# A change to a kernel

A Trainium2 kernel in raw Bass. Each change is traced through the code before it is run; then its result is given, and at the end why.

## The inputs

From the reference program:

~~~python
kernel_name = 'mk_flamingo_gated_d1_seqx_r8_75d11d'
~~~

The reference program's inputs, by name, type and shape:

~~~text
x: float32 [4, 512, 128]
ctx_1024: float32 [4, 77, 128]
mask_BxS2_bk0: bool [4, 77]
g_xattn: float32 [1]
g_ffn: float32 [1]
L0_xattn_W_Q: float32 [128, 128]
L0_xattn_b_Q: float32 [128]
L0_xattn_W_K: float32 [128, 128]
L0_xattn_b_K: float32 [128]
L0_xattn_W_V: float32 [128, 128]
L0_xattn_b_V: float32 [128]
L0_xattn_W_O: float32 [128, 128]
L0_xattn_b_O: float32 [128]
L0_ffn_Wr: float32 [128, 8]
L0_ffn_Wg: float32 [8, 128, 64]
L0_ffn_Wu: float32 [8, 128, 64]
L0_ffn_Wd: float32 [8, 64, 128]
L0_ffn_Sg: float32 [128, 128]
L0_ffn_Su: float32 [128, 128]
L0_ffn_Sd: float32 [128, 128]
L0_ffn_expert_bias: float32 [8]
~~~

## The kernel

This version passes the check below. Parts that the changes do not touch are left out, as marked.

~~~python
from contextlib import ExitStack
import concourse.bass as bass
from concourse import mybir
F32 = mybir.dt.float32
F32R = mybir.dt.float32r
U8 = mybir.dt.uint8
ALU = mybir.AluOpType
ACT = mybir.ActivationFunctionType
AX = mybir.AxisListType
P = 128
B = 4
S = 512
D = 128
NT = S // P
H = 16
DH = D // H
LK = 77
G = 4
HG = H // G
GR = HG * DH
TERMS = 3
KR = TERMS * GR
MR = 2 * H
GK = HG * LK
HALF = 2 * GK
NC = 5
CH = 2 * NC
GS = 436
E = 8
RR = 4 * E
FE = 64
# ... lines 32 to 34 left out
QB = 3
# ... lines 36 to 41 left out
MAXJ = [(0, 6), (6, 12), (12, 16)]
def chunk_rows(c):
    return min(P, HALF - P * c)
def kx_parts(half, c):
    parts = []
    if P * c < GK:
        parts.append((2 * half, 2 * half * GS + P * c))
    if P * c + chunk_rows(c) > GK:
        parts.append((2 * half + 1, 2 * half * GS + P + P * c))
    return parts
STEP = {
# ... lines 53 to 76 stand in the diff
        order += [("mx", b, n) for b, n in max_due(step)]
        for stage in ("mt", "k"):
            order += [(stage, b) for b in due(stage, step)]
        order += [("vr", b, i) for b, i in repeats_due(step)]
        order += [("rt", b) for b in due("rt", step)]
    return order
# ... lines 83 to 86 left out
def build(nc, x, ctx, mask, mask_t, g_att, g_ffn, w_q, b_q, b_qx, w_k, b_k, w_v, b_v, w_o, b_o,
          w_r, w_g, w_u, w_d, s_g, s_u, s_d, e_bias, out):
    with ExitStack() as stack:
# ... lines 90 to 95 left out
        X = sb("X", [P, B, NT, D])
        XR = sb("XR", [P, B, NT, D])
        CTX = sb("CTX", [LK, B, D])
        MASK8 = sb("MASK8", [LK, B, LK], U8); MASKT = sb("MASKT", [LK, B], U8)
        WQ = sb("WQ", [D, D]); WK = sb("WK", [D, D]); WV = sb("WV", [D, D]); WO = sb("WO", [D, D])
        BQ = sb("BQ", [D, 1]); BV = sb("BV", [D, 1]); BO = sb("BO", [P, D])
        BK = sb("BK", [KR, G]); BQX = sb("BQX", [KR, G])
# ... lines 103 to 106 left out
        ID = sb("ID", [P, P])
# ... lines 108 to 113 left out
        SEL = sb("SEL", [LK, 3, LK])
        VER = sb("VER", [P, NC, B])
        BD = sb("BD", [P, NC, H // 2, DH])
        MK = sb("MK", [KR, HG])
        MI = sb("MI", [P, H])
        TILE = sb("TILE", [P, NT])
        SELE0 = sb("SELE0", [P, E])
        SELE = sb("SELE", [P, E, FE], F32R)
# ... lines 122 to 124 left out
        INV = sb("INV", [LK, B, LK]); RV = sb("RV", [LK, B])
        NV = sb("NV", [LK, B]); NV1 = sb("NV1", [LK, B]); RNV = sb("RNV", [LK, B])
        VC = sb("VC", [LK, B]); ALLM = sb("ALLM", [LK, B]); VE = sb("VE", [LK, B])
        AI = sb("AI", [LK, B, 2, LK])
        CTK = sb("CTK", [D, B, LK]); CTV = sb("CTV", [D, B, 3 * LK])
        ST1 = sb("ST1", [P, B, NT, 6]); MV1 = sb("MV1", [P, B, NT, 2])
        VE1 = sb("VE1", [P, B, NT]); RS1 = sb("RS1", [P, B, NT])
# ... lines 132 to 135 left out
        KX = sb("KX", [KR + MR, QB, G * GS], F32R)
        VBD = sb("VBD", [P, QB, NC, 2, P])
        MX = sb("MX", [P, B, NT, H])
# ... lines 139 to 159 left out
        sring = [ps("sring0"), ps("sring1")]
        acc = [ps("acc0"), ps("acc1")]
        pre = ps("pre")
        post = ps("post")
        rw_bank, y_bank = acc[0], [pre, acc[1]]
        d_x = [sem(f"d_x{b}") for b in range(B)]
        d_mask = sem("d_mask"); d_ctx = sem("d_ctx"); d_att = sem("d_att"); d_ffn = sem("d_ffn")
        d_wq = sem("d_wq"); d_wk = sem("d_wk"); d_wv = sem("d_wv"); d_gate = sem("d_gate"); d_bq = sem("d_bq"); d_bq1 = sem("d_bq1")
        d_bk = sem("d_bk")
# ... lines 169 to 172 left out
        const_ready = sem("const_ready")
        xb_ready = sem("xb_ready"); rs1_ready = sem("rs1_ready"); rs2_ready = sem("rs2_ready")
        ex_ready = sem("ex_ready"); wffn_ready = sem("wffn_ready")
        dve = sem("dve")
        prep = sem("prep")
        var1_ready = sem("var1_ready"); xn_ready = sem("xn_ready"); ql_ready = sem("ql_ready")
        ct_ready = sem("ct_ready"); cv_ready = sem("cv_ready"); ks_ready = sem("ks_ready"); ver_ready = sem("ver_ready"); den_ready = sem("den_ready")
        mhl_ready = sem("mhl_ready")
        bias_ready = sem("bias_ready")
        drained = sem("drained")
# ... lines 183 to 186 left out
        wqx_ready = sem("wqx_ready"); q0h_ready = sem("q0h_ready"); q0l_ready = sem("q0l_ready")
        ct_done = sem("ct_done"); q0_done = sem("q0_done")
        tanh_ready = sem("tanh_ready"); ind_ready = sem("ind_ready"); m0_ready = sem("m0_ready")
        xnt_ready = sem("xnt_ready"); qh_ready = sem("qh_ready"); kx_ready = sem("kx_ready")
        exp_ready = sem("exp_ready"); ln_ready = sem("ln_ready"); rd_ready = sem("rd_ready")
        x2h_ready = sem("x2h_ready"); silu_ready = sem("silu_ready")
        filled = sem("filled")
        t1_done = sem("t1_done"); q_done = sem("q_done"); bo_done = sem("bo_done")
        s_done = sem("s_done"); pv_done = sem("pv_done");
# ... lines 196 to 203 stand in the diff
            return ap.rearrange("b (p t) d -> b p t d", t=NT)[b]
        def col(ap):
            return ap.rearrange("(p o) -> p o", o=1)
        def on_all(ap, n):
            return ap.rearrange("(o k) -> o k", o=1).to_broadcast([n, ap.shape[0]])
# ... lines 209 to 217 stand in the diff
            sp.dma_start(X[:, 2], tok(x, 2)).then_inc(d_x[2], 16)
            sp.dma_start(X[:, 3], tok(x, 3)).then_inc(d_x[3], 16)
            def send_q(b):
                if b >= QB:
                    sp.wait_ge(s_done, CH * (b - QB + 1))
                sp.wait_ge(qh_ready, b)
                for term, src in enumerate((QH, QH, QL)):
                    if src is QL:
                        sp.wait_ge(ql_ready, b)
                    for g in range(G):
# ... lines 228 to 230 left out
            def send_max(b):
                if b >= QB:
                    sp.wait_ge(s_done, CH * (b - QB + 1))
                sp.wait_ge(drained, DRAIN[("mt", b)] + 1)
                for t in range(NT):
                    sp.dma_start(QX[KR:KR + MR, b % QB, :, P * t:P * t + P].bitcast(F32),
                                 MT[MR * t:MR * t + MR, b % 2].bitcast(F32).unsqueeze(1).to_broadcast([MR, G, P])).then_inc(d_m[b], 16)
            sp.dma_start(WGU[:, 0, 0:EC * P].rearrange("d (e f) -> d e f", e=E), w_g.rearrange("e d f -> d e f")).then_inc(d_ffn, 16)
            sp.dma_start(WGU[:, 1, 0:EC * P].rearrange("d (e f) -> d e f", e=E), w_u.rearrange("e d f -> d e f")).then_inc(d_ffn, 16)
            sp.dma_start(WGU[:, 0, EC * P:], s_g).then_inc(d_ffn, 16)
            sp.dma_start(WGU[:, 1, EC * P:], s_u).then_inc(d_ffn, 16)
            sp.dma_start(WD[:, 0:EC, :], w_d.rearrange("(c e) f d -> (e f) c d", c=EC)).then_inc(d_ffn, 16)
# ... lines 243 to 250 left out
            for b in range(B - 1):
                sp.wait_ge(out_ready, b + 1)
                sp.dma_start(tok(out, b), OUT[:, b % 2]).then_inc(d_out[b], 16)
            for half in range(2):
                tiles = slice(NT // 2 * half, NT // 2 * (half + 1))
                sp.wait_ge(out_ready, B + half)
                sp.dma_start(tok(out, B - 1)[:, tiles], OUT[:, (B - 1) % 2, tiles]).then_inc(d_out[B - 1], 16)
            for b in range(B):
                sp.wait_ge(d_out[b], 32 if b == B - 1 else 16)
        @block.gpsimd
        def _(pool):
            steps = [0]
            def step(ins):
                steps[0] += 1
                ins.then_inc(pool_step, 1)
                pool.wait_ge(pool_step, steps[0])
            step(pool.memset(ID[:], 0.0))
            pool.affine_select(out=ID[:], in_=ID[:], compare_op=ALU.not_equal, fill=1.0, base=0,
                               pattern=[[-1, P]], channel_multiplier=1).then_inc(const_ready, 1)
# ... lines 270 to 291 stand in the diff
            pool.dma_start(BV[:], col(b_v)).then_inc(d_att, 16)
            pool.dma_start(BO[:], on_all(b_o, P)).then_inc(d_att, 16)
            pool.dma_start(EB[:], on_all(e_bias, P)).then_inc(d_att, 16)
            for e in range(E):
                last = pool.memset(RANK[:, e:e + 1], float(E - e))
# ... lines 297 to 302 stand in the diff
                pool.tensor_tensor(XR[:, b], X[:, b], BIAS[:].unsqueeze(1).to_broadcast([P, NT, D]), ALU.add).then_inc(xb_ready, 1)
            def denominators(b):
                if b == 0:
                    pool.wait_ge(ver_ready, 1)
                if b >= QB:
                    pool.wait_ge(pv_done, CH * (b - QB + 1))
                pool.tensor_tensor(VBD[:, b % QB].rearrange("p c a (t n) -> p c (a t) n", t=2)[:, :, 1:3], BD[:].rearrange("p c h d -> p c (h d)").unsqueeze(2).to_broadcast([P, NC, 2, D // 2]),
                                   VER[:, :, b:b + 1].unsqueeze(3).to_broadcast([P, NC, 2, D // 2]), ALU.mult).then_inc(den_ready, 1)
            pool.wait_ge(d_ffn, 16 * 7)
            pool.tensor_copy(WGUH[:], WGU[:]).then_inc(wffn_ready, 1)
            pool.tensor_copy(WRX[:, 0], WR[:]).then_inc(wffn_ready, 1)
            pool.wait_ge(wffn_ready, 2)
            pool.tensor_tensor(WRX[:, 1], WR[:], WRX[:, 0].bitcast(F32), ALU.subtract).then_inc(wffn_ready, 1)
# ... lines 316 to 334 stand in the diff
                    pool.wait_ge(var2_ready, b + 1)
                    rstd(MV2, VE2, RS2, b, rs2_ready)
                for b in due("pick", now):
                    pool.wait_ge(dm_ready, b + 1)
                    pool.tensor_tensor(EX[:, b], EULER[:], DM[:, b], ALU.pow).then_inc(ex_ready, 1)
# ... lines 340 to 345 stand in the diff
                act.dma_start(BQX[GR * term:GR * term + GR, :], b_qx).then_inc(d_bq, 16)
            def repeated(wx, w):
                return act.activation(wx, w[:].rearrange("p (g r) -> p g r", g=G).unsqueeze(2).to_broadcast([D, G, TERMS, GR]), ACT.Copy)
            act.wait_ge(d_wq, 16)
            repeated(WQX, WQ).then_inc(wqx_ready, 1)
            act.wait_ge(d_wk, 16)
            repeated(WKX[:], WK).then_inc(wqx_ready, 1)
            def xnt(b):
                act.wait_ge(t1_done, b + 1)
                if b == 2:
                    act.wait_ge(q0_done, G)
                if b == 3:
                    act.wait_ge(q_done, 1)
                act.activation(XNT[:, b % 2], pre[:], ACT.Copy).then_inc(xnt_ready, 1)
            def qh(b):
                act.wait_ge(q_done, b)
# ... lines 362 to 375 stand in the diff
                act.activation(QX[0:KR, 0, g], Q0_BANK[g][0:KR, :], ACT.Identity, bias=BQX[:, g:g + 1]).then_inc(q0h_ready, 1)
            def indicator(s):
                act.activation(KX[KR:KR + MR, s].rearrange("p (g c) -> p g c", g=G)[:, :, 0:GK]
                               .rearrange("p g (h k) -> p g h k", h=HG),
                               MI[KR:KR + MR, :].rearrange("p (g h) -> p g h", g=G).unsqueeze(3).to_broadcast([MR, G, HG, LK]),
                               ACT.Copy).then_inc(ind_ready, 1)
            def kx(b, heads=range(HG)):
                act.wait_ge(ks_ready, b + 1)
                if b >= QB:
                    act.wait_ge(s_done, CH * (b - QB + 1))
                for h in heads:
                    act.activation(KX[0:KR, b % QB].rearrange("p (g c) -> p g c", g=G)[:, :, LK * h:LK * h + LK],
                                   KS[:, b % 2].bitcast(F32), ACT.Copy, scale=MK[:, h:h + 1]).then_inc(kx_ready, 1)
            def exp(n):
# ... lines 390 to 393 left out
                act.activation(PROB[0:rows, n % PR], sring[n % 2][0:rows, :], ACT.Exp, scale=DH ** -0.5).then_inc(exp_ready, 1)
            def inverse(b, half):
                n = 2 * b + half
                num, den = (slice(0, 64), slice(64, P)) if half == 0 else (slice(64, P), slice(0, 64))
                act.wait_ge(pv_done, NC * (n + 1))
                act.activation(LD[num], acc[n % 2][den, :], ACT.Ln).then_inc(ln_ready, 1)
                act.wait_ge(ln_ready, n + 1)
                if n >= 2:
                    act.wait_ge(at_ready, n - 1)
                act.activation(RD[num], LD[num], ACT.Exp, scale=-1.0).then_inc(rd_ready, 1)
# ... lines 404 to 435 stand in the diff
                    act.wait_ge(drained, DRAIN[("up", n - 2)] + 1)
                act.activation(SL[:, n % 2], sring[n % 2][:], ACT.Silu).then_inc(silu_ready, 1)
            for now in range(CHUNKS + FFN):
                if now < CHUNKS:
                    exp(now)
                else:
                    silu(now - CHUNKS)
                for half in range(2):
                    for b in due(f"inverse{half}", now):
                        inverse(b, half)
                for b in due("xnt", now):
# ... lines 447 to 452 stand in the diff
                for b in due("x2h", now):
                    x2h(b)
        @block.vector
        def _(v):
            steps = [0]
            def step(ins):
                steps[0] += 1
                ins.then_inc(dve, 1)
                v.wait_ge(dve, steps[0])
            def mark(ins):
                steps[0] += 1
                ins.then_inc(dve, 1)
                return steps[0]
# ... lines 466 to 474 left out
            def ln1_stats(b):
                v.wait_ge(d_x[b], 16)
                stats(X, ST1, MV1, b, var1_ready)
            def ln1_apply(b):
                v.wait_ge(rs1_ready, b + 1)
                if b >= 2:
                    v.wait_ge(t1_done, b - 1)
                for t in range(NT):
                    v.tensor_scalar(XN[:, b % 2, t], X[:, b, t], MV1[:, b, t, 0:1], RS1[:, b, t:t + 1],
                                    ALU.subtract, ALU.mult).then_inc(xn_ready, 1)
# ... lines 485 to 490 left out
            def first_queries(g):
                lo = slice(2 * GR, KR)
                v.wait_ge(q0h_ready, g + 1)
                v.scalar_tensor_tensor(QX[lo, 0, g], Q0_BANK[g][lo, :], BQX[lo, g:g + 1], QX[lo, 0, g].bitcast(F32),
                                       ALU.add, ALU.subtract).then_inc(q0l_ready, 1)
# ... lines 496 to 498 left out
            def keys_k(b):
                bank = full(("k", b))
                v.tensor_tensor(KF[:, b % 2], bank[0:KR, 0:GK].rearrange("p (g k) -> p g k", g=G),
                                BK[:].unsqueeze(2).to_broadcast([KR, G, LK]), ALU.add).then_inc(drained, 1)
                v.wait_ge(drained, DRAIN[("k", b)] + 1)
                if b >= 2:
                    v.wait_ge(kx_ready, HG * (b - 1))
                step(v.tensor_copy(KS[:, b % 2], KF[:, b % 2]))
                lo = slice(GR, 2 * GR)
                v.tensor_tensor(KS[lo, b % 2], KF[lo, b % 2], KS[lo, b % 2].bitcast(F32), ALU.subtract).then_inc(ks_ready, 1)
            def keys_vr(b, i):
                bank = full(("vr", b, i))
                first, last = 4 * i, min(4 * i + 4, NC)
                if i == 0 and b >= QB:
                    v.wait_ge(pv_done, CH * (b - QB + 1))
                v.tensor_tensor(VBD[:, b % QB, first:last].rearrange("p c a (t n) -> p c (a t) n", t=2)[:, :, 0:4:3],
                                bank[:, 0:(last - first) * D].rearrange("p (c a n) -> p c a n", a=2, n=D // 2),
                                BD[:, first:last].rearrange("p c h d -> p c (h d)").unsqueeze(2).to_broadcast([P, last - first, 2, D // 2]),
# ... lines 517 to 524 stand in the diff
                hl = MHL[:, b].rearrange("p t g m r -> p (t g) m r")
                step(v.tensor_scalar(hl[:, :, 0, :], mx, -1.0, None, ALU.mult))
                v.scalar_tensor_tensor(hl[:, :, 1, :], mx, -1.0, hl[:, :, 0, :].bitcast(F32), ALU.mult, ALU.subtract).then_inc(mhl_ready, 1)
            def max_rows(b):
                bank = full(("mt", b))
                if b == 3:
                    v.wait_ge(d_m[1], 16 * NT)
                v.tensor_copy(MT[:, b % 2], bank[:, 0:P]).then_inc(drained, 1)
            def first_rows():
                bank = full(("mt", 0))
# ... lines 535 to 538 left out
                last.then_inc(drained, 1)
            def routing_rows(b):
                v.tensor_tensor(RWT[:, b].rearrange("p (t n) -> p t n", t=NT), full(("rt", b))[:, 0:P].unsqueeze(1).to_broadcast([P, NT, P]),
                                TILE[:].unsqueeze(2).to_broadcast([P, NT, P]), ALU.mult).then_inc(drained, 1)
# ... lines 543 to 549 left out
            def last_normalise(part):
                n = 2 * B - 1
                num, den, toks = slice(64, P), slice(0, 64), slice(S // 2 * part, S // 2 * (part + 1))
# ... lines 553 to 590 left out
            def first_pick(b):
                v.wait_ge(lg_ready, b + 1)
                v.wait_ge(const_ready, CONST_RANK)
# ... lines 594 to 599 left out
            def route_weights(b):
# ... lines 601 to 604 left out
                mark(v.tensor_tensor(RA[:, b], OH[:, b, 0], over_experts(W1[:, b]), ALU.mult))
                step(v.tensor_tensor(RB[:, b], OH[:, b, 1], over_experts(W2[:, b]), ALU.mult))
                step(v.tensor_tensor(RW[:, b], RA[:, b], RB[:, b], ALU.add))
                if b == 0:
                    v.wait_ge(const_ready, CONST_RHL)
                step(v.tensor_copy(RHL[:, b, :, 0:E], RW[:, b]))
                v.tensor_tensor(RHL[:, b, :, E:2 * E], RW[:, b], RHL[:, b, :, 0:E].bitcast(F32), ALU.subtract).then_inc(rhl_ready, 1)
            def finish_rows(b):
                v.wait_ge(y_done, b + 1)
                if b >= 2:
# ... lines 615 to 642 stand in the diff
                v.wait_ge(dve, mark_a)
                for b in range(b0, b1):
                    last = v.scalar_tensor_tensor(AI[:, b, 0], INV[:, b], RV[:, b:b + 1], AI[:, b, 0], ALU.mult, ALU.add)
# ... lines 646 to 667 stand in the diff
                bank = full(("up", n))
                if n < HR:
                    v.wait_ge(pv_done, CHUNKS - HR + n + 1)
# ... lines 671 to 675 left out
                if n == FFN - 1:
                    for at in (slice(0, S // 2), slice(S // 2, S)):
                        v.tensor_tensor(HID[:, n % HR, at], SL[:, n % 2, at], bank[:, at], ALU.mult).then_inc(last_hidden, 1)
                elif c == FC - 1:
                    v.tensor_tensor(HID[:, n % HR], SL[:, n % 2], bank[:], ALU.mult).then_inc(drained, 1)
                else:
                    v.wait_ge(rw_done, EC * b + c + 1)
                    v.tensor_tensor(AR[:, n % 2], SL[:, n % 2], rw_bank[:], ALU.mult).then_inc(ar_ready, 1)
                    v.wait_ge(ar_ready, EC * b + c + 1)
                    v.tensor_tensor(HID[:, n % HR], AR[:, n % 2], bank[:], ALU.mult).then_inc(drained, 1)
            for now in range(CHUNKS + FFN):
                if now >= CHUNKS:
                    hidden(now - CHUNKS)
                for half in range(2):
                    for b in due(f"normalise{half}", now):
                        normalise(b, half)
                for part in due("last_normalise", now):
                    last_normalise(part)
                for b, n in max_due(now):
                    maximum(b, n)
                for b in due("split_max", now):
# ... lines 697 to 702 stand in the diff
                    v.tensor_scalar(WOG[:], WO[:], TG[:, 0:1], None, ALU.mult).then_inc(prep, 1)
                    v.tensor_copy(BVB[:], BV[:].to_broadcast([D, P])).then_inc(prep, 1)
                for _ in due("bias", now):
                    v.wait_ge(bo_done, 1)
                    v.scalar_tensor_tensor(BIAS[:], BO[:], TG[:, 0:1], post[:, 0:D], ALU.mult, ALU.add).then_inc(bias_ready, 1)
                for b in due("mt", now):
                    max_rows(b)
                for b in due("k", now):
                    keys_k(b)
# ... lines 712 to 736 left out
            for half in range(2):
                v.wait_ge(y_done, B + half)
                tiles = slice(NT // 2 * half, NT // 2 * (half + 1))
                v.tensor_tensor(OUT[:, (B - 1) % 2, tiles], (y_bank[(B - 1) % 2], post)[half][:].rearrange("p (t d) -> p t d", t=NT)[:, tiles],
                                XR[:, B - 1, tiles], ALU.add).then_inc(out_ready, 1)
        @block.tensor
        def _(pe):
            def drained_bank(use):
                n = DRAIN[use]
# ... lines 746 to 765 stand in the diff
                    at = 2 * LK * (b - 2 * pair)
                    last = pe.matmul(post[:, at:at + 2 * LK], CTX[:, b], AI[:, b].rearrange("p a k -> p (a k)"), start=True, stop=True)
                if pair == 1:
                    for c in range(NC):
                        at = P * c % LK
                        last = pe.matmul(post[:, 4 * LK + B * c:4 * LK + B * c + B], SEL[:].rearrange("p a k -> p (a k)")[:, at:at + P], VE[:],
                                         start=True, stop=True)
                last.then_inc(ct_done, 1)
            def first_queries(g):
# ... lines 775 to 781 stand in the diff
                last.then_inc(filled, 1)
            def keys_vr(b, i):
                bank = drained_bank(("vr", b, i))
                pe.wait_ge(cv_ready, b // 2 + 1)
                for c in range(4 * i, min(4 * i + 4, NC)):
                    at = P * c % LK
                    last = pe.matmul(bank[:, D * (c - 4 * i):D * (c - 4 * i + 1)], CTV[:, b, at:at + P], WV[:], start=True, stop=True)
# ... lines 789 to 796 stand in the diff
                    at = GS * g + LK * (h - HG * g)
                    last = pe.matmul(bank[:, LK * (h - h0):LK * (end - h0)], QX[0:KR, b % QB, g, P * t:P * t + P],
                                     KX[0:KR, b % QB, at:at + LK * (end - h)], start=True, stop=True)
                    h = end
                last.then_inc(filled, 1)
            def max_rows(b):
                bank = drained_bank(("mt", b))
                pe.wait_ge(mhl_ready, b + 1)
                pe.transpose(bank[:, 0:P], MHL[:, b].rearrange("p t g m r -> p (t g m r)").bitcast(F32), ID[:]).then_inc(filled, 1)
# ... lines 806 to 831 left out
            def project(b):
# ... lines 833 to 842 left out
            def logits(b):
# ... lines 844 to 846 left out
                for t in range(NT):
                    toks = slice(P * t, P * t + P)
                    at = 2 * E * t
# ... lines 850 to 852 left out
            def routing_rows(b):
                pe.wait_ge(rhl_ready, b + 1)
                bank = drained_bank(("rt", b))
                pe.transpose(bank[:, 0:P], RHL[:, b].rearrange("p t r -> p (t r)").bitcast(F32), ID[:]).then_inc(filled, 1)
            def split_product(bank, w, c, b, done):
                at = slice(P * c, P * c + P)
# ... lines 859 to 861 left out
            def gate_up(n):
# ... lines 863 to 869 left out
                if c < EC:
# ... lines 871 to 876 left out
                    pe.matmul(rw_bank[:], SELE[:, 2 * c:2 * c + 2].rearrange("p e f -> p (e f)"), RWT[:, b], start=True, stop=True).then_inc(rw_done, 1)
            def down(n):
                b, k = n // FC, n % FC
                b, c = ffn_chunk(n)
                bank = y_bank[b % 2]
                if n < FFN - 1:
                    pe.wait_ge(drained, DRAIN[("up", n)] + 1)
# ... lines 884 to 892 left out
                for t in range(NT):
                    if n == FFN - 1 and t % (NT // 2) == 0:
                        pe.wait_ge(last_hidden, t // (NT // 2) + 1)
                    if b == B - 1 and t == NT // 2:
                        bank = post
                    last = pe.matmul(bank[:, D * t:D * t + D], HID[:, n % HR, P * t:P * t + P], WDG[:, c],
                                     start=(k == 0 and t in first), stop=(k == FC - 1 and t in final), skip_group_check=True)
                    if n == FFN - 1 and t == NT // 2 - 1:
# ... lines 901 to 931 stand in the diff
                    if now % CH == 0:
                        pe.wait_ge(ind_ready, min(now // CH + 1, QB))
                        if now > 0:
# ... lines 935 to 940 left out
                for b, n in max_due(now):
                    if n == 0:
                        pe.wait_ge(kx_ready, HG * (b + 1))
                        pe.wait_ge(d_q[b], 16 * TERMS * G)
# ... lines 945 to 949 left out
                for _ in due("bo", now):
                    pe.wait_ge(prep, PREP_BVB)
                    pe.wait_ge(ver_ready, 1)
                    pe.matmul(post[:, 0:D], BVB[:], WOG[:], start=True, stop=True).then_inc(bo_done, 1)
# ... lines 954 to 996 left out
~~~

## The check

Each version is built for the chip and then run in the instruction-level simulator with its race detector on. The run must end, and the outputs must be finite and agree with the reference within bounds. A version can fail by a data race, a semaphore race, a deadlock, NaN or inf, wrong values, a read of memory that it has not written, or a refusal by the build. The simulator fills memory that was never written with NaN and refuses most reads of bytes that still belong to an earlier tile. The race detector takes semaphore waits and drains, with what follows from them, as order. Queue order serves between TensorE's matmuls and transposes, except in the row-tile case below; on another engine it does not order a compute instruction's write after an earlier compute instruction's read, whatever the distance. It also counts as data races, when nothing orders them, two engines on one PSUM bank and 32-partition quadrant, reads included; two matmuls from different row tiles of one tiling mode into one bank and quadrant; and two Pool instructions in which different Q7 cores both read or both write the same 16 partitions, the cores being counted from each operand's start partition. A wait on an engine's compute instruction covers its earlier compute instructions. Most reads of SBUF or PSUM bytes last written under another tensor's name are refused, padding included.

## Change 1, to the kernel above

~~~diff
--- before.py
+++ after.py
@@ -53,24 +53,26 @@
     "ln1_stats": [None, None, 0, 6], "ln1_apply": [None, None, 1, 8],
     "t1": [None, None, 2, 12], "xnt": [None, None, 1, 12], "q": [None, None, 3, 14],
     "qh": [None, None, 2, 12], "ql": [None, None, 4, 14],
-    "k": [None, None, 4, 14], "kx": [None, None, 4, 14], "vr": [1, 5, 8, 16], "den": [None, None, None, 16],
-    "mx": [None, 0, 9, 20], "split_max": [None, 6, 16, 26], "mt": [None, 7, 17, 27],
+    "k": [None, None, 4, 14], "kx": [None, 0, 4, 14], "vr": [1, 5, 8, 16], "den": [None, None, None, 16],
+    "mx": [None, 1, 9, 20], "split_max": [None, 7, 16, 26], "mt": [None, 8, 17, 27],
     "inverse0": [9, 16, 25, 37], "normalise0": [10, 18, 27, 39], "inverse1": [12, 22, 31, None], "normalise1": [14, 24, 33, None],
     "last_normalise": [41, 42],
     "project": [15, 24, 34, 47], "residual": [15, 25, 35, 47], "ln2": [17, 27, 36, 48], "t2": [18, 28, 39, 49],
     "x2h": [17, 27, 38, 49], "x2l": [18, 28, 39, 49], "logits": [19, 29, 41, 50], "sum": [19, 30, 41, 49], "first_pick": [20, 31, 44, 49], "pick": [22, 32, 45, 50],
     "weights": [24, 34, 46, 52], "rt": [27, 35, 48, 54],
-    "wo": [0], "bo": [1], "bias": [6],
+    "wo": [0], "bo": [1], "bias": [2], "consts": [0],
 }
 def due(stage, step):
     return [b for b, at in enumerate(STEP[stage]) if at == step]
+def max_unit(b, n):
+    return (n % NT, n // NT) if b == 0 else (n // len(MAXJ), n % len(MAXJ))
 def max_due(step):
     return [(b, n) for b in range(B) if STEP["mx"][b] is not None and 0 <= step - STEP["mx"][b] < len(MAX_RUN)
             for n in range(sum(MAX_RUN[:step - STEP["mx"][b]]), sum(MAX_RUN[:step - STEP["mx"][b] + 1]))]
 def repeats_due(step):
     return [(b, i) for b in range(B) for i in range(2) if STEP["vr"][b] + i == step]
 def drain_order():
-    order = [("k", 0), ("k", 1)] + [("mx", 0, n) for n in range(3 * NT)] + [("mt", 0)]
+    order = [("k", 0)] + [("mx", 0, n) for n in range(3 * NT)] + [("mt", 0), ("k", 1)]
     for step in range(CHUNKS + FFN):
         if step >= CHUNKS:
             order.append(("up", step - CHUNKS))
@@ -196,8 +198,9 @@
         o_done = sem("o_done"); t2_done = sem("t2_done"); lg_done = sem("lg_done");
         gate_done = sem("gate_done"); rw_done = sem("rw_done"); y_chunk = sem("y_chunk"); y_done = sem("y_done")
         last_hidden = sem("last_hidden")
-        PREP_MK, PREP_MI, PREP_TILE, PREP_SELE0, PREP_SEL, PREP_SELE, PREP_AI, PREP_AI2, PREP_WO, PREP_BVB = range(1, 11)
-        CONST_ID, CONST_RHL, CONST_PAD, CONST_BD, CONST_RANK = 1, 2, 3, 5, 6
+        PREP_MK, PREP_MI, PREP_AI, PREP_AI1, PREP_SEL, PREP_AI2, PREP_TILE, PREP_SELE0, PREP_SELE, PREP_WO, PREP_BVB = range(1, 12)
+        CT_READY = [1, 2, 3, 3]
+        CONST_ID, CONST_RHL, CONST_PAD, CONST_RANK, CONST_BD = 1, 2, 3, 4, 6
         Q0_BANK = [sring[0], sring[1], acc[0], acc[1]]
         block = stack.enter_context(nc.Block())
         def tok(ap, b):
@@ -209,9 +212,8 @@
         @block.sync
         def _(sp):
             sp.dma_start(X[:, 0], tok(x, 0)).then_inc(d_x[0], 16)
-            sp.dma_start(MASK8[:], mask.rearrange("(o b) k -> o b k", o=1).to_broadcast([LK, B, LK])).then_inc(d_mask, 16)
-            sp.dma_start(MASKT[:], mask_t).then_inc(d_mask, 16)
-            sp.dma_start(CTX[:], ctx.rearrange("b k d -> k b d")).then_inc(d_ctx, 16)
+            for term in range(TERMS):
+                sp.dma_start(BK[GR * term:GR * term + GR, :], b_k).then_inc(d_bk, 16)
             sp.dma_start(X[:, 1], tok(x, 1)).then_inc(d_x[1], 16)
             sp.dma_start(WV[:], w_v).then_inc(d_wv, 16)
             sp.dma_start(BQ[:], col(b_q)).then_inc(d_bq1, 16)
@@ -270,22 +272,13 @@
             step(pool.memset(NEG_HALF[:], -0.5))
             step(pool.memset(EULER[:], 2.718281828459045))
             pool.memset(RHL[:].bitcast(F32), 0.0).then_inc(const_ready, 1)
-            for term in range(TERMS):
-                pool.dma_start(BK[GR * term:GR * term + GR, :], b_k).then_inc(d_bk, 16)
+            pad = KX[:].rearrange("p s (g c) -> p (s g) c", g=G)[:, :, GK:GS]
+            pool.memset(pad.bitcast(F32), 0.0).then_inc(const_ready, 1)
             def rstd(mv, ve, rs, b, ready):
                 step(pool.tensor_scalar(ve[:, b], mv[:, b, :, 1], EPS, None, ALU.add))
                 pool.tensor_tensor(rs[:, b], ve[:, b], NEG_HALF[:], ALU.pow).then_inc(ready, 1)
             pool.wait_ge(var1_ready, 1)
             rstd(MV1, VE1, RS1, 0, rs1_ready)
-            pad = KX[:].rearrange("p s (g c) -> p (s g) c", g=G)[:, :, GK:GS]
-            pool.memset(pad.bitcast(F32), 0.0).then_inc(const_ready, 1)
-            pool.wait_ge(var1_ready, 2)
-            rstd(MV1, VE1, RS1, 1, rs1_ready)
-            step(pool.memset(BD[:], 1.0))
-            step(pool.affine_select(out=BD[:], in_=BD[:], compare_op=ALU.is_ge, fill=0.0, base=0,
-                                    pattern=[[P, NC], [-LK, H // 2], [0, DH]], channel_multiplier=1))
-            pool.affine_select(out=BD[:], in_=BD[:], compare_op=ALU.is_ge, fill=0.0, base=LK - 1,
-                               pattern=[[-P, NC], [LK, H // 2], [0, DH]], channel_multiplier=-1).then_inc(const_ready, 2)
             pool.dma_start(GATES[:, 0:1], on_all(g_att, P)).then_inc(d_gate, 16)
             pool.dma_start(GATES[:, 1:2], on_all(g_ffn, P)).then_inc(d_gate, 16)
             pool.dma_start(WO[:], w_o).then_inc(d_att, 16)
@@ -297,6 +290,13 @@
                 if e < E - 1:
                     step(last)
             last.then_inc(const_ready, 1)
+            step(pool.memset(BD[:], 1.0))
+            step(pool.affine_select(out=BD[:], in_=BD[:], compare_op=ALU.is_ge, fill=0.0, base=0,
+                                    pattern=[[P, NC], [-LK, H // 2], [0, DH]], channel_multiplier=1))
+            pool.affine_select(out=BD[:], in_=BD[:], compare_op=ALU.is_ge, fill=0.0, base=LK - 1,
+                               pattern=[[-P, NC], [LK, H // 2], [0, DH]], channel_multiplier=-1).then_inc(const_ready, 2)
+            pool.wait_ge(var1_ready, 2)
+            rstd(MV1, VE1, RS1, 1, rs1_ready)
             def residual_bias(b):
                 pool.wait_ge(d_x[b], 16)
                 pool.wait_ge(bias_ready, 1)
@@ -316,19 +316,16 @@
             pool.tensor_tensor(WGUL[:], WGU[:], WGUH[:].bitcast(F32), ALU.subtract).then_inc(wffn_ready, 1)
             pool.wait_ge(tanh_ready, 1)
             pool.tensor_scalar(WDG[:], WD[:], TG[:, 1:2], None, ALU.mult).then_inc(wffn_ready, 1)
-            pool.wait_ge(const_ready, CONST_RANK)
-            denominators(0)
+            pool.wait_ge(const_ready, CONST_BD)
+            for b in range(QB):
+                denominators(b)
             pool.wait_ge(var1_ready, 3)
             rstd(MV1, VE1, RS1, 2, rs1_ready)
-            denominators(1)
+            for b in range(B):
+                residual_bias(b)
             pool.wait_ge(var1_ready, 4)
             rstd(MV1, VE1, RS1, 3, rs1_ready)
-            residual_bias(0)
-            denominators(2)
             for now in range(CHUNKS + FFN):
-                for b in due("project", now):
-                    if b + 1 < B:
-                        residual_bias(b + 1)
                 for b in due("den", now):
                     denominators(b)
                 for b in due("residual", now):
@@ -340,6 +337,9 @@
         @block.scalar
         def _(act):
             nc.scalar.preload_act_table_set("natural_log_exp_and_others")
+            act.dma_start(MASK8[:], mask.rearrange("(o b) k -> o b k", o=1).to_broadcast([LK, B, LK])).then_inc(d_mask, 16)
+            act.dma_start(MASKT[:], mask_t).then_inc(d_mask, 16)
+            act.dma_start(CTX[:], ctx.rearrange("b k d -> k b d")).then_inc(d_ctx, 16)
             act.dma_start(WQ[:], w_q).then_inc(d_wq, 16)
             act.dma_start(WK[:], w_k).then_inc(d_wk, 16)
             for term in range(TERMS):
@@ -362,14 +362,19 @@
                 if b >= 3:
                     act.wait_ge(d_q[b - 2], 16 * TERMS * G)
                 act.activation(QH[:, b % 2], pre[:], ACT.Identity, bias=BQ[:]).then_inc(qh_ready, 1)
-            def first_context(pair):
-                act.wait_ge(ct_done, pair + 1)
+            def first_context():
+                act.wait_ge(ct_done, 1)
+                act.activation(CTK[:, 0], post[:, 0:LK], ACT.Copy).then_inc(ct_ready, 1)
+            def context(pair):
+                act.wait_ge(ct_done, pair + 2)
                 pairs = slice(2 * pair, 2 * pair + 2)
                 both = post[:, 0:4 * LK].rearrange("p (b a k) -> p b a k", b=2, a=2)
-                act.activation(CTK[:, pairs], both[:, :, 0], ACT.Copy).then_inc(ct_ready, 1)
                 act.activation(CTV[:, pairs].rearrange("p b (r k) -> p b r k", r=3),
                                both[:, :, 1].unsqueeze(2).to_broadcast([D, 2, 3, LK]), ACT.Copy).then_inc(cv_ready, 1)
-                if pair == 1:
+                if pair == 0:
+                    act.activation(CTK[:, 1], both[:, 1, 0], ACT.Copy).then_inc(ct_ready, 1)
+                else:
+                    act.activation(CTK[:, pairs], both[:, :, 0], ACT.Copy).then_inc(ct_ready, 1)
                     act.activation(VER[:].rearrange("p c b -> p (c b)"), post[:, 4 * LK:4 * LK + NC * B], ACT.Copy).then_inc(ver_ready, 1)
             def first_queries(g):
                 act.wait_ge(q0_done, g + 1)
@@ -404,32 +409,32 @@
             def x2h(b):
                 act.wait_ge(t2_done, b + 1)
                 act.activation(X2H[:, b], post[:], ACT.Copy).then_inc(x2h_ready, 1)
+            first_context()
             xnt(0)
-            first_context(0)
             act.wait_ge(d_bq, 48)
             first_queries(0)
             first_queries(1)
+            kx(0, range(HG // 2))
             first_queries(2)
             first_queries(3)
-            kx(0)
+            context(0)
             xnt(1)
             act.wait_ge(d_bq1, 16)
             qh(1)
-            kx(1)
             act.wait_ge(prep, PREP_MI)
             indicator(0)
-            indicator(1)
-            first_context(1)
             act.wait_ge(d_gate, 32)
             act.activation(TG[:], GATES[:], ACT.Tanh).then_inc(tanh_ready, 1)
             nc.scalar.preload_act_table_set("natural_log_exp_and_others")
-            indicator(2)
+            context(1)
+            indicator(1)
             def first_rows(t):
                 act.wait_ge(filled, DRAIN[("mt", 0)] + 1)
                 act.activation(QX[KR:KR + MR, 0, :, P * t:P * t + P],
                                dring[DRAIN[("mt", 0)] % 2][MR * t:MR * t + MR, 0:P].unsqueeze(1).to_broadcast([MR, G, P]), ACT.Copy).then_inc(m0_ready, 1)
             for t in range(NT // 2):
                 first_rows(t)
+            indicator(2)
             def silu(n):
                 act.wait_ge(gate_done, n + 1)
                 if n >= 2:
@@ -447,6 +452,9 @@
                     xnt(b)
                 for b in due("qh", now):
                     qh(b)
+                if now in (STEP["kx"][1], STEP["kx"][1] + 1):
+                    at = HG // 2 * (now - STEP["kx"][1])
+                    kx(1, range(at, at + HG // 2))
                 for b in range(2, B):
                     if 0 <= now - STEP["kx"][b] < HG:
                         kx(b, [now - STEP["kx"][b]])
@@ -517,8 +525,9 @@
                                 ALU.mult).then_inc(drained, 1)
             def maximum(b, n):
                 bank = full(("mx", b, n))
-                h0, h1 = MAXJ[n % 3]
-                v.tensor_reduce(MX[:, b, n // 3, h0:h1], bank[:, 0:(h1 - h0) * LK].rearrange("p (h k) -> p h k", k=LK), AX.X, ALU.max).then_inc(drained, 1)
+                t, j = max_unit(b, n)
+                h0, h1 = MAXJ[j]
+                v.tensor_reduce(MX[:, b, t, h0:h1], bank[:, 0:(h1 - h0) * LK].rearrange("p (h k) -> p h k", k=LK), AX.X, ALU.max).then_inc(drained, 1)
             def split_max(b):
                 v.wait_ge(drained, DRAIN[("mx", b, 3 * NT - 1)] + 1)
                 mx = MX[:, b].rearrange("p t (g r) -> p (t g) r", g=G)
@@ -615,28 +624,11 @@
                     v.wait_ge(d_out[b - 2], 16)
                 bank = y_bank[b % 2]
                 v.tensor_tensor(OUT[:, b % 2].rearrange("p t d -> p (t d)"), bank[:], XR[:, b].rearrange("p t d -> p (t d)"), ALU.add).then_inc(out_ready, 1)
-            v.wait_ge(const_ready, CONST_ID)
-            v.tensor_reduce(MK[:], ID[0:KR, 0:KR].rearrange("p (j h d) -> p h j d", j=TERMS, h=HG), AX.XY, ALU.add).then_inc(prep, 1)
-            v.tensor_reduce(MI[KR:KR + MR].rearrange("p (g h) -> p g h", g=G), ID[KR:KR + MR, KR:KR + MR].rearrange("p (g j h) -> p g h j", g=G, j=2), AX.X, ALU.add).then_inc(prep, 1)
-            v.tensor_reduce(TILE[:], ID[:].rearrange("p (t r) -> p t r", t=NT), AX.X, ALU.add).then_inc(prep, 1)
-            v.tensor_reduce(SELE0[:], ID[:].rearrange("p (t j e) -> p e t j", t=NT, j=4)[:, :, :, 0:2], AX.XY, ALU.add).then_inc(prep, 1)
-            v.tensor_copy(SEL[:], ID[0:LK, 0:LK].unsqueeze(1).to_broadcast([LK, 3, LK])).then_inc(prep, 1)
-            v.wait_ge(prep, PREP_SELE0)
-            v.tensor_copy(SELE[:], SELE0[:].unsqueeze(2).to_broadcast([P, E, FE])).then_inc(prep, 1)
-            ln1_stats(0)
-            v.wait_ge(d_mask, 32)
-            mark(v.tensor_scalar(VC[:], MASKT[:], -1.0, 1.0, ALU.mult, ALU.add))
-            step(v.tensor_copy(INV[:], MASK8[:]))
-            step(v.tensor_reduce(NV[:], INV[:], AX.X, ALU.add))
-            step(v.tensor_scalar(NV1[:], NV[:], -1.0, float(LK), ALU.mult, ALU.add))
-            ln1_apply(0)
-            mark(v.tensor_scalar(ALLM[:], NV1[:], 0.0, None, ALU.is_equal))
-            step(v.tensor_scalar(NV1[:], NV1[:], 1.0, None, ALU.max))
+            def first_keys(h):
+                v.wait_ge(ks_ready, 1)
+                v.tensor_scalar(KX[0:KR, 0].rearrange("p (g c) -> p g c", g=G)[:, :, LK * h:LK * h + LK],
+                                KS[:, 0].bitcast(F32), MK[:, h:h + 1], None, ALU.mult).then_inc(kx_ready, 1)
             ident = ID[0:LK, 0:LK].unsqueeze(1).to_broadcast([LK, B, LK])
-            step(v.reciprocal(RNV[:], NV1[:]))
-            mark(v.tensor_tensor(VE[:], VC[:], ALLM[:], ALU.add))
-            step(v.tensor_tensor(RV[:], RNV[:], VC[:], ALU.mult))
-            mark(v.tensor_tensor(AI[:, :, 1], ident, VE[:].unsqueeze(2).to_broadcast([LK, B, LK]), ALU.mult))
             def mixing(b0, b1):
                 for b in range(b0, b1):
                     mark_a = mark(v.scalar_tensor_tensor(AI[:, b, 0], ID[0:LK, 0:LK], VC[:, b:b + 1], ID[0:LK, 0:LK], ALU.mult, ALU.mult))
@@ -646,22 +638,48 @@
                     if b < b1 - 1:
                         mark(last)
                 last.then_inc(prep, 1)
-            mixing(0, 2)
-            ln1_stats(1)
-            mixing(2, B)
-            first_queries(0)
-            ln1_apply(1)
+            v.wait_ge(const_ready, CONST_ID)
+            v.tensor_reduce(MK[:], ID[0:KR, 0:KR].rearrange("p (j h d) -> p h j d", j=TERMS, h=HG), AX.XY, ALU.add).then_inc(prep, 1)
+            v.tensor_reduce(MI[KR:KR + MR].rearrange("p (g h) -> p g h", g=G), ID[KR:KR + MR, KR:KR + MR].rearrange("p (g j h) -> p g h j", g=G, j=2), AX.X, ALU.add).then_inc(prep, 1)
+            v.wait_ge(d_mask, 32)
+            mark(v.tensor_scalar(VC[:], MASKT[:], -1.0, 1.0, ALU.mult, ALU.add))
+            step(v.tensor_copy(INV[:], MASK8[:]))
+            step(v.tensor_reduce(NV[:], INV[:], AX.X, ALU.add))
+            step(v.tensor_scalar(NV1[:], NV[:], -1.0, float(LK), ALU.mult, ALU.add))
+            ln1_stats(0)
+            mark(v.tensor_scalar(ALLM[:], NV1[:], 0.0, None, ALU.is_equal))
+            step(v.tensor_scalar(NV1[:], NV1[:], 1.0, None, ALU.max))
+            step(v.reciprocal(RNV[:], NV1[:]))
+            mark(v.tensor_tensor(VE[:], VC[:], ALLM[:], ALU.add))
+            step(v.tensor_tensor(RV[:], RNV[:], VC[:], ALU.mult))
+            mixing(0, 1)
+            ln1_apply(0)
+            mark(v.tensor_tensor(AI[:, :, 1], ident, VE[:].unsqueeze(2).to_broadcast([LK, B, LK]), ALU.mult))
             v.wait_ge(d_bk, 48)
             keys_k(0)
-            for g in range(1, G):
-                first_queries(g)
-            keys_k(1)
+            for h in range(HG // 2, HG):
+                first_keys(h)
+            first_queries(0)
+            first_queries(1)
             for n in range(3 * NT):
                 maximum(0, n)
                 if n == 1:
+                    first_queries(2)
+                if n == 3:
+                    mixing(1, 2)
+                    first_queries(3)
+                if n == 4:
+                    ln1_stats(1)
+                if n == 5:
+                    v.tensor_copy(SEL[:], ID[0:LK, 0:LK].unsqueeze(1).to_broadcast([LK, 3, LK])).then_inc(prep, 1)
+                    mixing(2, B)
+                if n == 6:
+                    ln1_apply(1)
+                if n == 10:
                     ql(1)
             split_max(0)
             first_rows()
+            keys_k(1)
             v.wait_ge(const_ready, CONST_BD)
             def hidden(n):
                 b, c = ffn_chunk(n)
@@ -697,6 +715,11 @@
                     split_max(b)
                 for b in due("ql", now):
                     ql(b)
+                for _ in due("consts", now):
+                    v.tensor_reduce(TILE[:], ID[:].rearrange("p (t r) -> p t r", t=NT), AX.X, ALU.add).then_inc(prep, 1)
+                    v.tensor_reduce(SELE0[:], ID[:].rearrange("p (t j e) -> p e t j", t=NT, j=4)[:, :, :, 0:2], AX.XY, ALU.add).then_inc(prep, 1)
+                    v.wait_ge(prep, PREP_SELE0)
+                    v.tensor_copy(SELE[:], SELE0[:].unsqueeze(2).to_broadcast([P, E, FE])).then_inc(prep, 1)
                 for _ in due("wo", now):
                     v.wait_ge(tanh_ready, 1)
                     v.wait_ge(d_att, 64)
@@ -746,20 +769,28 @@
                 if n >= 2:
                     pe.wait_ge(drained, n - 1)
                 return dring[n % 2]
+            def spin(bank, times):
+                for _ in range(times):
+                    pe.matmul(bank[:, 0:P], ID[:], ID[:], start=True, stop=True)
             def t1(b):
-                pe.wait_ge(xn_ready, NT * (b + 1))
                 if b == 1:
                     pe.wait_ge(xnt_ready, 1)
                 if b >= 2:
                     pe.wait_ge(qh_ready, b - 1)
                     pe.wait_ge(ql_ready, b - 1)
                 for t in range(NT):
+                    pe.wait_ge(xn_ready, NT * b + t + 1)
                     last = pe.transpose(pre[:, P * t:P * t + P], XN[:, b % 2, t], ID[:])
                 last.then_inc(t1_done, 1)
             def q(b):
                 pe.wait_ge(xnt_ready, b + 1)
                 pe.matmul(pre[:], WQ[:], XNT[:, b % 2], start=True, stop=True).then_inc(q_done, 1)
+            def first_context():
+                pe.wait_ge(d_ctx, 16)
+                pe.wait_ge(prep, PREP_AI)
+                pe.matmul(post[:, 0:LK], CTX[:, 0], AI[:, 0, 0], start=True, stop=True).then_inc(ct_done, 1)
             def context(pair):
+                pe.wait_ge(ct_ready, pair + 1)
                 if pair > 0:
                     pe.wait_ge(cv_ready, pair)
                 for b in (2 * pair, 2 * pair + 1):
@@ -775,7 +806,7 @@
                 pe.matmul(Q0_BANK[g][0:KR, :], WQX[:, g].rearrange("p j r -> p (j r)"), XNT[:, 0], start=True, stop=True).then_inc(q0_done, 1)
             def keys_k(b):
                 bank = drained_bank(("k", b))
-                pe.wait_ge(ct_ready, b // 2 + 1)
+                pe.wait_ge(ct_ready, CT_READY[b])
                 for g in range(G):
                     last = pe.matmul(bank[0:KR, LK * g:LK * g + LK], WKX[:, g].rearrange("p a r -> p (a r)"), CTK[:, b],
                                      start=True, stop=True)
@@ -789,8 +820,8 @@
                 last.then_inc(filled, 1)
             def maximum(b, n):
                 bank = drained_bank(("mx", b, n))
-                t = n // 3
-                h0, h1 = MAXJ[n % 3]
+                t, j = max_unit(b, n)
+                h0, h1 = MAXJ[j]
                 h = h0
                 while h < h1:
                     g, end = h // HG, min(h1, (h // HG + 1) * HG)
@@ -901,31 +932,38 @@
                         last.then_inc(y_done, 1)
                 last.then_inc(y_done if k == FC - 1 else y_chunk, 1)
             pe.wait_ge(const_ready, CONST_ID)
+            spin(acc[1], 14)
+            first_context()
             t1(0)
-            pe.wait_ge(d_ctx, 16)
-            pe.wait_ge(prep, PREP_AI)
-            context(0)
-            pe.wait_ge(wqx_ready, 1)
-            pe.wait_ge(xnt_ready, 1)
-            first_queries(0)
             pe.wait_ge(wqx_ready, 2)
             keys_k(0)
-            first_queries(1)
-            first_queries(2)
-            first_queries(3)
-            keys_k(1)
-            t1(1)
+            pe.wait_ge(xnt_ready, 1)
+            for g in range(G):
+                first_queries(g)
+            pe.wait_ge(kx_ready, HG)
+            for n in range(3 * NT):
+                if n % NT == 0:
+                    pe.wait_ge(q0l_ready, n // NT + 2)
+                if n in (4, 5, 6, 9, 10):
+                    spin(sring[0], 2)
+                if n == 7:
+                    pe.wait_ge(prep, PREP_AI1)
+                    context(0)
+                if n == 8:
+                    t1(1)
+                if n == 11:
+                    q(1)
+                maximum(0, n)
+            spin(sring[0], 2)
+            max_rows(0)
+            spin(sring[0], 6)
             pe.wait_ge(d_wv, 16)
             pe.wait_ge(prep, PREP_AI2)
             context(1)
-            q(1)
-            pe.wait_ge(kx_ready, HG)
-            pe.wait_ge(q0l_ready, G)
-            for n in range(3 * NT):
-                maximum(0, n)
-            max_rows(0)
+            keys_k(1)
             pe.wait_ge(drained, DRAIN[("mt", 0)] + 1)
             pe.wait_ge(m0_ready, NT // 2)
+            pe.wait_ge(kx_ready, HG)
             pe.wait_ge(const_ready, CONST_PAD)
             for now in range(CHUNKS + FFN + LAG):
                 if now < CHUNKS:
~~~

### Trace

1. Hunks in order. STEP: "kx"[1]=0, "mx"[1]=1, split 7, "mt" 8, bias 2, new "consts" 0; `max_unit`; `drain_order` puts ("k",1) after ("mt",0). Semaphore constants renumbered, CT_READY added. SP loads BK; ACT loads MASK8, MASKT, CTX. Pool: pad memset earlier, RANK before BD, rstd(1) later, the first `QB` `denominators` and then all `residual_bias` ahead of the loop. ACT: `first_context`, `context`, half of `kx(0)`, later `kx(1)`, indicators moved. DVE: `first_keys`, a new prologue, interleaved max loop, "consts". PE: `spin`, per-tile waits in `t1`, `first_context`, new prologue.

2. prep numbering. DVE issues MK 1, MI 2, mixing(0,1) 3, then in the max loop mixing(1,2) 4 at n==3, SEL 5 and mixing(2,B) 6 at n==5, then at step 0 TILE 7, SELE0 8, SELE 9, WOG 10, BVB 11. "consts" stands ahead of "wo". This matches `range(1, 12)`. PE reads SEL and VE in context(1) behind PREP_AI2=6, and SELE only after the "bo" wait on PREP_BVB=11. TILE is read by `routing_rows` from step 27.

3. const_ready: ID 1, RHL 2, pad 3, RANK 4, BD +2 = 6. The constants say 4 for RANK and 6 for BD. `first_pick` waits on 4, DVE and Pool wait on CONST_BD before BD is used, and PE waits on 3 for the pad.

4. Drain ring. DRAIN is k0=0, mx n = n+1, mt0=13, k1=14. DVE increments `drained` in keys_k(0), twelve maxima, first_rows, keys_k(1); PE fills in the same order. k0 and k1 use dring[0], mt0 uses dring[1]. Index 15 goes to dring[1] again, which ACT `first_rows` also reads; PE has waited `m0_ready, NT // 2` before the loop, so that read is over. The DVE half of `first_rows` is left out; ACT keeps quadrants 0 and 1.

5. Do the reordered maxima read queries too early? For b=0, t=n%4 and j=n//4. j=0 covers heads 0-5, groups 0 and 1; PE waits q0l_ready>=2 at n=0. j=1 covers heads 6-11, groups 1 and 2; it waits 3. j=2 covers heads 12-15, group 3; it waits 4. DVE supplies fq(2) after maximum 1 and fq(3) after maximum 3, both before PE's waits at n=4 and n=8 need more from PE. MX receives every (t, j) once, and `split_max` waits on the twelfth.

6. kx_ready now has two producers: ACT heads 0 and 1, DVE heads 2 and 3. Could ACT's kx(1) meet PE's wait for 4 in place of DVE's? kx(1) waits ks_ready>=2, raised by DVE keys_k(1), which follows both `first_keys` on DVE; a wait covers earlier instructions of that engine. ACT's own two precede kx(1). So 4 can only mean all four. The KX columns are disjoint by h. MK and KS are covered by `v.wait_ge(ks_ready, 1)`. keys_k(2) waits 4 before rewriting KS[:,0], after both readers. The operands are SBUF fp32 with a [P,1] scalar, legal on VectorE.

7. post bank. first_context writes 0:LK; ACT copies CTK[:,0], ct_ready 1. PE context(0) waits ct_ready 1, then overwrites. ACT context(0) waits ct_done 2, copies CTV pair 0 and then CTK[:,1], ct_ready 2. PE context(1) waits ct_ready 2 and cv_ready 1; ACT context(1) waits ct_done 3, giving ct_ready 3 and then VER. CT_READY=[1,2,3,3] fits each keys_k. context(0) reads AI[:,0:2], with plane 1 written before mixing(1,2) on DVE, so PREP_AI1 covers it. "bo" waits ver_ready; bias at step 2 reads post before project(0) at step 15, which waits bias_ready 1, overwrites it.

8. spin. `spin(acc[1], 14)` reads ID after CONST_ID; acc[1] is next written by PE's own first_queries(3). `spin(sring[0], 2)` begins at n=4, after q0l_ready>=3; DVE fq(0) has read sring[0], and it waited q0h_ready, so ACT has too. These are full-array matmuls on one row tile, so TensorE order holds up to the scores in sring[0].

9. pre bank. t1(1) at n=8 waits xnt_ready 1, so xnt(0) has read. q(1) at n=11 waits xnt_ready 2. DVE calls ql(1) after maximum 10; does that stall PE at n=11? q(1) precedes maximum(0,11) and needs only ACT; maximum(0,11) needs drained>=11, which is mx 9. No cycle. The body of `ql` is left out.

10. Deadlock walk. DVE ln1_stats(0) leads to Pool rstd(0), DVE ln1_apply(0), PE t1(0), keys_k(0), DVE ks_ready and ACT xnt(0), then first_queries, kx half, maxima. Pool waits var1_ready 2, raised at DVE n==4; ln1_apply(1) at n==6 takes rs1_ready 2; t1(1) at PE n=8 follows mx 6 and 7, already issued. ACT context(0) waits ct_done 2 from PE n=7, then xnt(1), qh(1). ACT context(1) needs d_gate, whose DMAs Pool issues before rstd(1).

11. Main loop. Step 1: PE max for b=1 waits kx_ready 8; ACT gives two at now=0 and two at now=1 after exp(1), whose scores precede the max on PE. d_q[1] needs qh(1), ql(1), both in the prologue. Pool rstd(2) needs ver_ready, tanh_ready, d_ffn and DVE step 0, and ln1_apply(2) at step 1 gets it. `residual_bias` needs bias_ready at DVE step 2, and rstd(3) needs step 6, applied at 8. mt(1) at 8 precedes chunk 10.

12. DVE hazards in the moved mask block: ALLM reads NV1 and the next instruction overwrites NV1 in place, with only `mark` between. Under the stated rule this write after read is suspect, but the version that passes has that adjacent pair exactly, with the same marks, and ends the check; the change adds no exposure. VE, RV and RNV reads stand behind `step` waits.

13. DMA moves: d_bk 3×16=48, d_mask 32, d_ctx 16, each waited in full. Only the queues differ, and none casts.

14. Forecast: the riskiest new access is DVE's share of KX slot 0 on a counter shared with ACT, closed by `act.wait_ge(ks_ready, b + 1)` for kx(1) behind DVE's own order. No printed line gives a fault; left-out lines of `ql`, `first_rows` and the PE loop are the residue. A pass is expected.

Verdict before the run: it passes the check (chance of passing: 82 in 100).

### Result

The version deadlocked.

~~~text
DeadlockException: Deadlock detected!
simulate(): machine quiescent with 9 timeline(s) still parked — deadlock:
  Core 0: PE waits for ACT, ACT waits for PE.
  Core 0: PE is stuck at I-1424 (EventSemaphore, just before kernel.py:829): kx_ready (Sem167) is 6 and must be >= 8. ACT I-312 (Activation, kernel.py:392) would add 1, but comes 2 instructions after I-309, where ACT is stuck; 9 more instructions would add to it.
  Core 0: ACT is stuck at I-309 (EventSemaphore, just before kernel.py:359): t1_done (Sem174) is 2 and must be >= 3. PE I-1456 (Matmult, kernel.py:783) would add 1, but comes 21 instructions after I-1424, where PE is stuck; 1 more instruction would add to it.
  Core 0: DVE is stuck at I-696 (TensorReduce, kernel.py:530): filled (Sem173) is 15 and must be >= 16. PE I-1426 (Matmult, kernel.py:829) would add 1, but comes 2 instructions after I-1424, where PE is stuck; 72 more instructions would add to it.
  Core 0: PL is stuck at I-207 (TensorTensor, kernel.py:303): bias_ready (Sem145) is 0 and must be >= 1. DVE I-712 (TensorScalarPtr, kernel.py:730) would add 1, but comes 10 instructions after I-696, where DVE is stuck.
  Core 0: SP is stuck at I-83 (DMACopy, kernel.py:231): qh_ready (Sem166) is 1 and must be >= 2. ACT I-317 (Activation, kernel.py:364) would add 1, but comes 5 instructions after I-309, where ACT is stuck; 1 more instruction wou
~~~

## Trying a fix

PE at line 829 has kx_ready 6 and needs 8. ACT, stuck before line 359, has t1_done 2 and needs 3. The count 6 is four for batch 0 plus two from kx(1) at step 0. At step 1 ACT runs exp(1), then `xnt(b)` for batch 2, before the second kx(1) half. The third t1_done comes from t1(2), which PE reaches at step 2, after the step 1 maxima that wait for 8. The diff set this off by placing `if now in (STEP["kx"][1], STEP["kx"][1] + 1):` after xnt and qh. DVE, PL and SP follow; the SP line is cut. A repair must give the last two increments before that wait. Moving the block ahead of xnt keeps the schedule and the wait for 8. Later kx steps 4-7 and 14-17 finish before maxima 9 and 20.

~~~diff
--- before.py
+++ after.py
@@ -449,11 +449,11 @@
                     for b in due(f"inverse{half}", now):
                         inverse(b, half)
+                if now in (STEP["kx"][1], STEP["kx"][1] + 1):
+                    at = HG // 2 * (now - STEP["kx"][1])
+                    kx(1, range(at, at + HG // 2))
                 for b in due("xnt", now):
                     xnt(b)
                 for b in due("qh", now):
                     qh(b)
-                if now in (STEP["kx"][1], STEP["kx"][1] + 1):
-                    at = HG // 2 * (now - STEP["kx"][1])
-                    kx(1, range(at, at + HG // 2))
                 for b in range(2, B):
                     if 0 <= now - STEP["kx"][b] < HG:
~~~

The kx(1) half at step 1 needs only ks_ready 2, already raised by keys_k(1), so kx_ready reaches 8 before ACT waits for t1(2). PE can then finish its step 1 maxima and issue t1(2) at step 2. No access or count changes. The remaining risk is a second fault in the later steps, which the deadlock kept from running, especially in the left-out PE loop and the bank reuse after the delayed batch 1 maxima. Chance of passing: 85 in 100.

The patched version passed the check.

The pass confirms that the cycle is gone and that no further fault of the later steps shows in the check; the version was not run on a chip. The patch cures the fault without a new wait. It gives up only the old order: `xnt(2)` now queues behind two `kx` activations. "A repair must give the last two increments before that wait" is too strong if "that wait" is ACT's wait for `t1(2)`: starting batch 1's maxima after `t1(2)`, with the later stages moved to match, would also break this cycle, untested.

## Why change 1 failed

The deciding rule, from the code and the message: an engine's stream does not pass an unmet wait. In the kernel before the change the whole `kx(1)` ran in ACT's prologue, ahead of the loop's first `xnt`.

A chip run is not shown, but the cycle lies in the program's own waits. The Trainium skill's page on debugging hangs lists unsatisfiable semaphore waits as a cause, so a chip would hang.

The trace in hindsight. Step 11 went wrong: "ACT gives two at now=0 and two at now=1 after exp(1), whose scores precede the max on PE." It assumed that nothing blocking lies between `exp(1)` and the second half of `kx(1)`. The printed ACT loop, PE's wait for `kx_ready` and the table's entries for `kx`, `xnt`, `t1` and `mx` pointed to the cycle before any run. The lines of PE's loop that issue `t1` are left out; the message places `t1(2)` after the stuck wait.

Step 10 walked for deadlock but stopped at the prologue, and Step 11 checked counts without walking ACT's body in order. Step 14's "No printed line gives a fault" is therefore false, and so is its forecast of a pass; the fault was not in the left-out lines it names as the residue.

Step 12 closed the in-place NV1 rewrite only because the passing kernel has the same pair. The patched version passes with it as well; the message says nothing of it.

To carry over. When a prologue stage moves into a software-pipelined loop, list each engine's waits in body order for the steps concerned. Check that no wait ahead of the moved increment needs, directly or through other engines, work that is issued only after a wait on that increment.
